# A change to a kernel

A Trainium2 kernel in raw Bass. Each change is traced through the code before it is run; then its result is given, and at the end why.

## The inputs

From the reference program:

~~~python
kernel_name = 'mk_decoder_preln_d4_seqx_r8_54ed21'
~~~

The reference program's inputs, by name, type and shape:

~~~text
x: float32 [4, 256, 256]
ctx_2048: float32 [4, 256, 256]
L0_attn_Wq: float32 [256, 512]
L0_attn_Wk: float32 [256, 256]
L0_attn_Wv: float32 [256, 256]
L0_attn_Wo: float32 [512, 256]
L0_ffn_up_kernel: float32 [256, 1024]
L0_ffn_up_bias: float32 [1024]
L0_ffn_down_kernel: float32 [1024, 256]
L0_ffn_down_bias: float32 [256]
L1_attn_ln1_g: float32 [256]
L1_attn_ln1_b: float32 [256]
L1_attn_ln2_g: float32 [256]
L1_attn_ln2_b: float32 [256]
L1_attn_tm_w: float32 [256]
L1_attn_tm_u: float32 [256]
L1_attn_tm_mu_r: float32 [256]
L1_attn_tm_mu_k: float32 [256]
L1_attn_tm_mu_v: float32 [256]
L1_attn_tm_Wr: float32 [256, 256]
L1_attn_tm_Wk: float32 [256, 256]
L1_attn_tm_Wv: float32 [256, 256]
L1_attn_tm_Wout: float32 [256, 256]
L1_attn_cm_mu_r: float32 [256]
L1_attn_cm_mu_k: float32 [256]
L1_attn_cm_Wr: float32 [256, 256]
L1_attn_cm_Wk: float32 [256, 256]
L1_attn_cm_Wv: float32 [256, 256]
L1_xattn_gamma: float32 []
L1_ffn_down_w: float32 [256, 128]
L1_ffn_down_b: float32 [128]
L1_ffn_up_w: float32 [128, 256]
L1_ffn_up_b: float32 [256]
L1_ffn_router_w: float32 [256, 8]
L1_ffn_router_b: float32 [8]
L1_ffn_shared_w1: float32 [128, 128]
L1_ffn_shared_b1: float32 [128]
L1_ffn_shared_w2: float32 [128, 128]
L1_ffn_shared_b2: float32 [128]
L1_ffn_core_w: float32 [256, 256]
L1_ffn_core_b: float32 [256]
L1_ffn_e0_w1: float32 [128, 128]
L1_ffn_e0_b1: float32 [128]
L1_ffn_e0_w2: float32 [128, 128]
L1_ffn_e0_b2: float32 [128]
L1_ffn_e1_w1: float32 [128, 256]
L1_ffn_e1_b1: float32 [256]
L1_ffn_e1_w2: float32 [256, 128]
L1_ffn_e1_b2: float32 [128]
L1_ffn_e2_w1: float32 [128, 384]
L1_ffn_e2_b1: float32 [384]
L1_ffn_e2_w2: float32 [384, 128]
L1_ffn_e2_b2: float32 [128]
L1_ffn_e3_w1: float32 [128, 512]
L1_ffn_e3_b1: float32 [512]
L1_ffn_e3_w2: float32 [512, 128]
L1_ffn_e3_b2: float32 [128]
L1_ffn_e4_w1: float32 [128, 128]
L1_ffn_e4_b1: float32 [128]
L1_ffn_e4_w2: float32 [128, 128]
L1_ffn_e4_b2: float32 [128]
L1_ffn_e5_w1: float32 [128, 256]
L1_ffn_e5_b1: float32 [256]
L1_ffn_e5_w2: float32 [256, 128]
L1_ffn_e5_b2: float32 [128]
L1_ffn_e6_w1: float32 [128, 384]
L1_ffn_e6_b1: float32 [384]
L1_ffn_e6_w2: float32 [384, 128]
L1_ffn_e6_b2: float32 [128]
L1_ffn_e7_w1: float32 [128, 512]
L1_ffn_e7_b1: float32 [512]
L1_ffn_e7_w2: float32 [512, 128]
L1_ffn_e7_b2: float32 [128]
L2_attn_wq: float32 [256, 256]
L2_attn_wk: float32 [256, 64]
L2_attn_wv: float32 [256, 64]
L2_attn_wo: float32 [256, 256]
L2_ffn_router_w: float32 [16, 256]
L2_ffn_w_gate: float32 [16, 256, 176]
L2_ffn_w_up: float32 [16, 256, 176]
L2_ffn_w_down: float32 [16, 176, 256]
L2_ffn_sh_gate: float32 [256, 704]
L2_ffn_sh_up: float32 [256, 704]
L2_ffn_sh_down: float32 [704, 256]
L2_ffn_sh_gate_w: float32 [256, 1]
L3_attn_wq: float32 [256, 256]
L3_attn_wk: float32 [256, 64]
L3_attn_wv: float32 [256, 64]
L3_attn_wo: float32 [256, 256]
L3_xattn_w: float32 [256]
L3_xattn_u: float32 [256]
L3_ffn_W_up: float32 [1024, 256]
L3_ffn_W_gate: float32 [1024, 256]
L3_ffn_W_down: float32 [256, 1024]
~~~

## The kernel

This version passes the check below. Parts that the changes do not touch are left out, as marked.

~~~python
from contextlib import ExitStack
import numpy as np
import concourse.bass as bass
from concourse import mybir
F32 = mybir.dt.float32
BF16 = mybir.dt.bfloat16
U32 = mybir.dt.uint32
ALU = mybir.AluOpType
ACT = mybir.ActivationFunctionType
AX = mybir.AxisListType.X
P = 128
B, T, D = 4, 256, 256
TT = B * T // P
KD = D // P
CH = 512
NCH = B * T // CH
# ... lines 17 to 41 left out
PARTS_Q = (0, 0, 1, 0, 1, 2, 1, 2)
PARTS_K = (0, 1, 0, 2, 1, 0, 2, 1)
NSTACK = {8: 8, 16: 6}
def columns(sizes):
    at, n = {}, 0
    for name, size in sizes.items():
        at[name] = (n, size)
# ... lines 49 to 53 left out
V_AT, V_N = columns(V_SIZES)
R_AT, R_N = columns(R_SIZES)
RING2 = 4
RINGG = 2
# ... lines 58 to 61 left out
C_AT, C_N = columns(C_SIZES)
# ... lines 63 to 65 left out
        at, n = C_AT[name]
# ... lines 67 to 71 left out
    for hd, paired in ((32, False), (8, True), (16, False)):
# ... lines 73 to 80 left out
        rows = np.zeros((P, r, 4))
# ... lines 82 to 96 left out
def build_decoder(nc, x, ctx, wa, wb, wl, w2f, vec, rowv, const, out):
    es = ExitStack()
    def sb(name, shape, dt=F32):
        return es.enter_context(nc.sbuf_tensor(name, shape, dt))
    def sem(name):
        return es.enter_context(nc.semaphore(name))
    X = sb("X", [P, TT, D])
    H = sb("H", [P, TT, D])
    HT = sb("HT", [P, KD, B * T])
    CX = sb("CX", [P, TT, D])
    CXT = sb("CXT", [P, KD, B * T])
    WA = sb("WA", [P, A_N])
    VEC = sb("VEC", [P, V_N])
# ... lines 110 to 115 left out
    PS = es.enter_context(nc.psum_tensor("PS", [P, 8, 512], F32))
    gate_rows = nc.dram_tensor("gate_rows", [E2 + 1, B * T], F32, kind="Internal").ap()
    q_parts, k_parts = (nc.dram_tensor(x, [3, D, B * T], BF16, kind="Internal").ap() for x in ("q_parts", "k_parts"))
    xq_parts, xk_parts = (nc.dram_tensor(x, [3, TT * P, D], BF16, kind="Internal").ap() for x in ("xq_parts", "xk_parts"))
    def part(store, at, name, k=None):
# ... lines 121 to 126 left out
    vv = lambda name: part(VEC, V_AT, name)
# ... lines 128 to 141 left out
    S = {n: sem(n) for n in names}
    done = dict.fromkeys(names, 0)
    def link(eng, ins, name):
        done[name] += 1
        ins.then_inc(S[name], 1)
        eng.wait_ge(S[name], done[name])
# ... lines 148 to 166 left out
            def _(dve):
                dve.tensor_copy(identb[:], ident)
                dve.tensor_scalar(maskb[:], cst("tril"), -1.0, -NEG, ALU.add, ALU.mult)
            @block.tensor
            def _(pe):
                pe.wait_ge(S["ctx_in"], 16)
                for g in range(TT // 2):
                    for k in range(KD):
                        for j in range(2):
                            last = pe.transpose(PS[:, g, k * 256 + j * P:k * 256 + (j + 1) * P],
                                                CX[:, 2 * g + j, k * P:(k + 1) * P], ident)
                    last.then_inc(S["ctx_turned"], 1)
            @block.scalar
            def _(act):
                for g in range(TT // 2):
                    act.wait_ge(S["ctx_turned"], g + 1)
                    act.activation(CXT[:, :, g * 256:(g + 1) * 256],
                                   PS[:, g, :].rearrange("p (k n) -> p k n", k=KD), ACT.Copy)
    def layernorm(src, dst, dstT=None, gain=None, shift=None, first=False, rows=None, pre=None, split=None):
        with ExitStack() as st:
# ... lines 187 to 189 left out
            std = st.enter_context(nc.sbuf_tensor("std" + tag, [P, TT], F32))
# ... lines 191 to 194 left out
            with nc.Block() as block:
# ... lines 196 to 253 left out
                if split is not None:
                    @block.gpsimd
                    def _(pool):
# ... lines 257 to 260 left out
                        for g in range(NG + 1):
                            if g < NG:
                                pool.wait_ge(S["part_h"], d["part_h"] + g + 1)
                                pool.tensor_tensor(split[1][:, g], dst[:, 2 * g:2 * g + 2, :], split[0][:, g, 0], ALU.subtract
                                                   ).then_inc(S["rest"], 1)
# ... lines 266 to 268 left out
                    def _(sp):
                        for g in range(NG):
                            split[2](sp, g, d)
# ... lines 272 to 298 left out
    def add_product(dst):
        def pre(dve, g):
            v = dst[:, 2 * g:2 * g + 2, :]
            link(dve, dve.tensor_tensor(v, v, PS[:, 2 * g:2 * g + 2, 0:D], ALU.add), "dve_chain")
        return pre
# ... lines 304 to 307 left out
            link(dve, dve.tensor_tensor(v, ps, v, ALU.add), "dve_chain")
# ... lines 309 to 311 left out
    def attention(hd, units, causal, scale, q_of, k_of, v_of, out_of, softcap=None, gamma=None,
# ... lines 313 to 318 left out
        with ExitStack() as st:
# ... lines 320 to 325 left out
            PR = tmp("PR", [P, 2, 2, 512])
            PT = tmp("PT", [P, 2, 2, 512])
# ... lines 328 to 350 left out
            with nc.Block() as block:
                if stack is not None:
                    @block.sync
                    def _(sp):
                        stack[3](sp)
                @block.gpsimd
                def _(pool):
# ... lines 358 to 365 left out
                    def batch(bb, last):
                        for u in range(units):
# ... lines 368 to 372 left out
                            pool.tensor_copy(QS[:, u % 2, :], q_of(bb, u)).then_inc(S["q_staged"], 1)
# ... lines 374 to 466 left out
                def _(dve):
                    dve.nop().then_inc(S["copied_a"], 1)
                    dve.nop().then_inc(S["heads_out"], 2)
                    def maxima(bb, i):
                        G = bb * NU + i
                        pr = i % 2
                        if softcap is not None:
                            dve.wait_ge(S["bias"], G + (1 + d["bias"]))
# ... lines 475 to 488 left out
                        dve.tensor_scalar(NB[:, pr], MX[:, pr], -scale, None, ALU.mult).then_inc(S["bias"], 1)
# ... lines 490 to 494 left out
                    def normalise(bb, u):
# ... lines 496 to 506 left out
                        ins.then_inc(S["heads_out"], 1)
# ... lines 508 to 527 left out
                def _(act):
                    act.nop().then_inc(S["copied_b"], 1)
                    act.nop().then_inc(S["exps"], 2)
                    def exps(bb, i):
# ... lines 532 to 534 left out
                        if softcap is not None:
                            act.wait_ge(S["scores"], G + (1 + 2 * npair + d["scores"]))
                            for m in range(2):
                                n = P * (m + 1) if causal else T
                                v = PR[:, pr, :, m * T:m * T + n]
                                ins = act.activation(v, PS[:, 2 * pr:2 * pr + 2, m * T:m * T + n], ACT.Tanh, scale=scale / softcap)
                                if m == 1:
                                    ins.then_inc(S["exps"], 1)
                            act.wait_ge(S["exps"], G + (3 + d["exps"]))
                            for m in range(2):
                                n = P * (m + 1) if causal else T
                                v = PR[:, pr, :, m * T:m * T + n]
                                ins = act.activation(v, v, ACT.Exp, scale=softcap)
                            ins.then_inc(S["bias"], 1)
                            return
                        act.wait_ge(S["bias"], G + (1 + d["bias"]))
                        for h in range(2):
                            for m in range(2):
                                n = P * (m + 1) if causal else T
                                ins = act.activation(PR[:, pr, h, m * T:m * T + n], PS[:, 2 * pr + h, m * T:m * T + n],
                                                     ACT.Exp, bias=NB[:, pr, 2 * h + m:2 * h + m + 1], scale=scale)
                        ins.then_inc(S["exps"], 1)
# ... lines 557 to 578 left out
    def project(w, nq, hd, QT, KT, V, arrived=None, split=None, first=None):
# ... lines 580 to 583 left out
        work = [(w["q"], w["qp"], QT, j, c) for j in range(nq) for c in range(NCH)]
        work += [(w["k"], w["kp"], KT, j, c) for j in range(2) for c in range(NCH)]
        if split is not None:
            work = [(a, ap, to, j, c) for c in range(NCH) for (a, ap, to, j, c2) in work if c2 == c]
        NW = len(work) // NCH
        with ExitStack() as st:
            tag = str(nc.next_id())
            if split is not None:
                SPL = st.enter_context(nc.sbuf_tensor("SPL" + tag, [P, NW, 3, CH], BF16))
            RC = st.enter_context(nc.sbuf_tensor("RC" + tag, [P, 2, CH], F32))
            RS = st.enter_context(nc.sbuf_tensor("RS" + tag, [P, 2, CH], F32))
            ROT, REST = RC, RS
            with nc.Block() as block:
                @block.tensor
                def _(pe):
                    if arrived is not None:
                        pe.wait_ge(*arrived)
# ... lines 601 to 616 left out
                def _(dve):
                    if first is not None:
                        first(dve)
                    for n, (_, _, dst, j, c) in enumerate(work):
                        dve.wait_ge(S["proj"], d["proj"] + n + 1)
                        if split is not None and n >= 2:
                            dve.wait_ge(S["part_l"], d["part_l"] + n - 1)
# ... lines 624 to 629 left out
                        if split is None:
                            dve.tensor_tensor(dst[:, j, c * CH:(c + 1) * CH], RC[:, n % 2], RS[:, n % 2], ALU.add)
                        else:
                            dve.tensor_tensor(ROT[:, n % 2], RC[:, n % 2], RS[:, n % 2], ALU.add).then_inc(S["rope_sum"], 1)
                if split is not None:
                    @block.gpsimd
                    def _(pool):
                        for n in range(len(work)):
                            spl = SPL[:, n % NW]
                            pool.wait_ge(S["rope_sum"], d["rope_sum"] + n + 1)
                            pool.wait_ge(S["part_h"], d["part_h"] + n + 1)
                            pool.tensor_tensor(REST[:, n % 2], ROT[:, n % 2], spl[:, 0], ALU.subtract).then_inc(S["rest"], 1)
                            pool.wait_ge(S["part_m"], d["part_m"] + n + 1)
# ... lines 643 to 659 stand in the diff
        done["proj"] += len(work)
        done["rope_cos"] += len(work)
        done["rope_sin"] += len(work)
        done["v_proj"] += TT
        done["v_out"] += TT
        if split is not None:
            for name in ("rope_sum", "part_h", "rest", "part_m", "part_l"):
                done[name] += len(work)
    def fetch_parts(sp, hd, dst, src, order, name):
        for base in range(2 if hd == 8 else 1):
            for j in range(NSTACK[hd]):
# ... lines 671 to 680 stand in the diff
            SK = s2.enter_context(nc.sbuf_tensor(f"SK{layer}", [P, nbase, 4, B * T], BF16))
            rows = nbase * NSTACK[hd] * hd
            at0 = dict(done)
            NR = nbase * NSTACK[hd] * 2 * 16
            def fetch(sp, c):
                cs = slice(c * CH, (c + 1) * CH)
                if hd == 8:
                    half = lambda a, which, u: a[which, u * P:(u + 1) * P, cs]
                    q_src = lambda which, u: half(q_parts, which, u).rearrange("(a d) t -> d a t", d=hd)
                    k_src = lambda which, u: half(k_parts, which, u).rearrange("(s r d) t -> d s r t", r=r, d=hd)[:, :, 0]
                else:
                    q_src = lambda which, base: q_parts[which, :, cs].rearrange("(a d) t -> d a t", d=hd)
# ... lines 693 to 713 stand in the diff
            def arrivals(bb):
                c = bb * T // CH if isinstance(bb, int) else 1
                return [(f"stacked{c}", at0[f"stacked{c}"] + NR)]
            per = nq // 2
            def queries(b, u, s, quad, lo, n):
                blk = s * r + quad if hd == 8 else (4 * u + s) * r + quad
                return SQ[0:rows, blk, bass.ds(b * T + lo, n)]
            def keys(b, u, s, quad, lo, n):
                a = SK[0:rows, u, s] if hd == 8 else SK[0:rows, 0, 2 * u + s // 2]
                return a[:, bass.ds(b * T + lo, n)]
            attention(hd, nq, True, scale, q_of=None, k_of=None,
                      v_of=lambda b, u, n: V[:, 2 * b + n, (u // per) * P:(u // per + 1) * P],
                      out_of=lambda b, u: (QT[:, u, bass.ds(b * T, T)], None),
# ... lines 727 to 733 stand in the diff
            QT = st.enter_context(nc.sbuf_tensor(f"QT{layer}", [P, nq, B * T], F32))
            KT = st.enter_context(nc.sbuf_tensor(f"KT{layer}", [P, 2, B * T], F32))
            V = st.enter_context(nc.sbuf_tensor(f"V{layer}", [P, TT, D], F32))
            project(w, nq, hd, QT, KT, V, arrived)
            per = nq // 2
            attention(hd, nq, True, scale,
                      q_of=lambda b, u: QT[:, u, bass.ds(b * T, T)],
                      k_of=lambda b, u: KT[:, u // per, bass.ds(b * T, T)],
# ... lines 742 to 747 stand in the diff
                  k_of=lambda b, u: CX[:, 2 * b + u, :],
                  v_of=lambda b, u, n: CXT[:, n, bass.ds((2 * b + u) * P, P)],
                  out_of=lambda b, u: (X[:, 2 * b + u, :], True), gamma=gamma)
    def quantise_fp4():
        raw = WA[:, A_AT["upT0"][0]:A_AT["upT0"][0] + 4096]
        n = 2048
        tag = str(nc.next_id())
        with ExitStack() as st:
            def tmp(name, shape, dt=F32):
                return st.enter_context(nc.sbuf_tensor(name + tag, shape, dt))
            AB, SG, LO, HI = (tmp(x, [P, n]) for x in ("AB", "SG", "LO", "HI"))
            am, pw, iv = (tmp(x, [P, n // 32]) for x in ("am", "pw", "iv"))
            grp = lambda a: a[:].rearrange("p (g w) -> p g w", w=32)
            wide = lambda a: a[:].rearrange("p (g w) -> p g w", w=1).to_broadcast([P, n // 32, 32])
            d = dict(done)
            with nc.Block() as block:
                @block.scalar
                def _(act):
# ... lines 766 to 770 left out
                    for g in range(8):
                        act.wait_ge(S["turned"], d["turned"] + g + 1)
                        if g < 4:
                            k, f = g // 2, 4 * (g % 2)
                            dst = wA("up0", KD)[:, k, f * P:(f + 4) * P]
# ... lines 776 to 801 left out
                @block.tensor
                def _(pe):
                    upT, dnT = wA("upT0", 8), wA("dnT0", KD)
                    for g in range(8):
                        pe.wait_ge(S["dve_mark"], d["dve_mark"] + 1 + g // 4)
                        for j in range(4):
                            if g < 4:
                                src = upT[:, 4 * (g % 2) + j, (g // 2) * P:(g // 2 + 1) * P]
                            else:
                                f = 2 * (g - 4) + j // 2
                                src = dnT[:, j % 2, f * P:(f + 1) * P]
                            last = pe.transpose(PS[:, g, j * P:(j + 1) * P], src, ident)
                        last.then_inc(S["turned"], 1)
# ... lines 815 to 821 stand in the diff
        with ExitStack() as st:
            def tmp(name, shape, dt=F32):
                return st.enter_context(nc.sbuf_tensor(name + tag, shape, dt))
            AO = tmp("AO", [P, NCH, CH])
            MO = tmp("MO", [P, NCH, CH])
            HO = tmp("HO", [P, NCH, CH])
            with nc.Block() as block:
                if load is not None:
                    @block.sync
                    def _(sp):
                        load(sp, d)
# ... lines 833 to 839 stand in the diff
                            pe.wait_ge(S[name], d[name] + NCH * (i - 1) + c + 1)
                        for half, w in enumerate((up, gate) if two else (up,)):
                            for k in range(KD):
                                last = pe.matmul(PS[:, 2 * c + half, :], w(i, k), HT[:, k, c * CH:(c + 1) * CH],
                                                 start=k == 0, stop=k == KD - 1)
                        last.then_inc(S["up_ps"], 1)
                    def go_down(i, c):
                        src, name = (HO, "pool_mark") if gates is not None else (MO, "mult_out") if two else (AO, "act_out")
                        pe.wait_ge(S[name], d[name] + NCH * i + c + 1)
                        for j in range(TPC):
                            t = c * TPC + j
                            last = pe.matmul(PS[:, 4 + t // 2, (t % 2) * D:(t % 2 + 1) * D], src[:, c, j * P:(j + 1) * P],
                                             down(i), start=i == 0 and t % 2 == 0, stop=i == n - 1,
                                             skip_group_check=True)
                        last.then_inc(S["down_ps"], 1)
                    for c in range(NCH):
                        go_up(0, c)
                    for i in range(n):
                        for c in range(NCH):
# ... lines 859 to 862 left out
                def _(act):
                    for i in range(n):
                        for c in range(NCH):
                            act.wait_ge(S["up_ps"], d["up_ps"] + NCH * i + c + 1)
                            if i >= 1:
                                name = "mult_out" if two else "down_ps"
                                act.wait_ge(S[name], d[name] + NCH * (i - 1) + c + 1)
                            if two:
                                ins = act.activation(AO[:, c], PS[:, 2 * c, :], ACT.Silu,
                                                     scale=1.0 if scales is None else scales[:, 0:1])
                            else:
                                ins = act.activation(AO[:, c], PS[:, 2 * c, :], ACT.Gelu_apprx_tanh, bias=bias[:, i:i + 1])
                            ins.then_inc(S["act_out"], 1)
                if two:
                    @block.vector
                    def _(dve):
                        for i in range(n):
                            for c in range(NCH):
                                dve.wait_ge(S["act_out"], d["act_out"] + NCH * i + c + 1)
                                if i >= 1:
                                    name = "pool_mark" if gates is not None else "down_ps"
                                    dve.wait_ge(S[name], d[name] + NCH * (i - 1) + c + 1)
                                if scales is None:
                                    ins = dve.tensor_tensor(MO[:, c], PS[:, 2 * c + 1, :], AO[:, c], ALU.mult)
                                else:
# ... lines 888 to 893 stand in the diff
                        row = rv("b_dn0").rearrange("p (a n) -> p a n", a=1).to_broadcast([P, TT, D])
                        pool.tensor_tensor(X[:], X[:], row, ALU.add).then_inc(S["pool_mark"], 1)
                if gates is not None:
                    @block.gpsimd
                    def _(pool):
                        for i in range(n):
                            for c in range(NCH):
                                pool.wait_ge(S["mult_out"], d["mult_out"] + NCH * i + c + 1)
                                if c == 0:
                                    pool.wait_ge(S[f"g_slot{i % RINGG}"], 32 * (i // RINGG + 1))
                                if i >= 1:
                                    pool.wait_ge(S["down_ps"], d["down_ps"] + NCH * (i - 1) + c + 1)
                                pool.tensor_tensor(HO[:, c], MO[:, c], gates(i)[:, c * CH:(c + 1) * CH],
                                                   ALU.mult).then_inc(S["pool_mark"], 1)
            for name, k in (("up_ps", NCH * n), ("down_ps", NCH * n), ("act_out", NCH * n),
                            ("mult_out", NCH * n if two else 0),
                            ("pool_mark", NCH * n if gates is not None else 1 if bias is not None else 0)):
                done[name] += k
    def mixing():
        tag = str(nc.next_id())
        st = ExitStack()
        def tmp(name, shape, dt=F32):
            return st.enter_context(nc.sbuf_tensor(name + tag, shape, dt))
# ... lines 917 to 920 left out
        RR = tmp("RR", [P, KD, B * T])
# ... lines 922 to 946 left out
            def _(dve):
                dve.memset(AP_[:, :, :, 0:1], 0.0)
                dve.tensor_scalar(us[:], vv("u"), -float(np.log(1e-8)), None, ALU.add)
        layernorm(H, N, to_padded, vv("ln1_g"), vv("ln1_b"))
        d = dict(done)
        with nc.Block() as block:
            @block.vector
            def _(dve):
                link(dve, dve.tensor_tensor(DF[:], cur, prev, ALU.subtract), "dve_chain")
                for n, mu in enumerate(("mu_r", "mu_k", "mu_v")):
                    mix(dve, d, n, mu)
                for m, (j, c) in enumerate(halves):
                    dve.wait_ge(S["act_out"], d["act_out"] + NHV + m + 1)
                    link(dve, dve.tensor_tensor(piece(RR, j, c), piece(RR, j, c), piece(EK, j, c), ALU.mult), "dve_chain")
                for m, (j, c) in enumerate(halves):
                    dve.wait_ge(S["up_ps"], d["up_ps"] + 2 * NHV + m + 1)
                    dve.tensor_tensor(piece(RR, j, c), piece(RR, j, c), PS[:, m, :], ALU.mult)
            @block.tensor
            def _(pe):
                products(pe, d, 0, wA("wr", KD), 0)
                products(pe, d, 1, wA("wk", KD), 4)
                products(pe, d, 2, wA("wv", KD), 0, "act_out")
            @block.scalar
            def _(act):
                for n in range(2):
                    for m, (j, c) in enumerate(halves):
                        act.wait_ge(S["up_ps"], d["up_ps"] + n * NHV + m + 1)
                        act.activation(piece((RR, EK)[n], j, c), PS[:, 4 * n + m, :], ACT.Sigmoid,
                                       **({"bias": us[:, j:j + 1]} if n else {})).then_inc(S["act_out"], 1)
# ... lines 976 to 978 left out
        layernorm(H, N, to_padded, vv("ln2_g"), vv("ln2_b"), pre=add_product(H),
                  rows=(lambda k, t: RR[:, k, t * P:(t + 1) * P], lambda k: wA("wout", KD)[:, k, :], KD))
# ... lines 981 to 983 left out
            def _(dve):
                link(dve, dve.tensor_tensor(DF[:], cur, prev, ALU.subtract), "dve_chain")
                for n, mu in enumerate(("cmu_k", "cmu_r")):
                    mix(dve, d, n, mu)
                for m, (j, c) in enumerate(halves):
                    dve.wait_ge(S["act_out"], d["act_out"] + m + 1)
                    dve.tensor_tensor(piece(EK, j, c), piece(EK, j, c), PS[:, m, :], ALU.mult)
            @block.tensor
            def _(pe):
                products(pe, d, 0, wA("ck", KD), 0)
                pe.wait_ge(S["dve_mark"], d["dve_mark"] + 2 * KD)
                for t in range(TT):
                    for k in range(KD):
                        last = pe.matmul(PS[:, 4 + t // 2, (t % 2) * D:(t % 2 + 1) * D], flat(XM[:, 1, k])[:, t * P:(t + 1) * P],
                                         wA("cr", KD)[:, k, :], start=k == 0, stop=k == KD - 1)
                    if t % 2:
                        last.then_inc(S["up_ps"], 1)
            @block.scalar
            def _(act):
                for m, (j, c) in enumerate(halves):
                    act.wait_ge(S["up_ps"], d["up_ps"] + m + 1)
                    act.activation(piece(EK, j, c), PS[:, m, :], ACT.Relu).then_inc(S["act_out"], 1)
                for g in range(TT // 2):
                    act.wait_ge(S["up_ps"], d["up_ps"] + NHV + g + 1)
                    act.activation(N[:, 2 * g:2 * g + 2, :], PS[:, 4 + g, :].rearrange("p (t n) -> p t n", t=2), ACT.Sigmoid)
# ... lines 1009 to 1018 left out
    def route(E, extra, weights, logits_of, gates_of, G, GT):
# ... lines 1020 to 1022 left out
        with ExitStack() as st:
# ... lines 1024 to 1029 left out
            with nc.Block() as block:
                @block.tensor
                def _(pe):
                    for t in range(TT):
                        for k in range(KD):
                            last = pe.matmul(PS[:, 0, t * EW:(t + 1) * EW], HT[:, k, t * P:(t + 1) * P], weights[:, k, :],
                                             start=k == 0, stop=k == KD - 1)
                    last.then_inc(S["pe_mark"], 1)
                    pe.wait_ge(S["gates"], d["gates"] + 1)
                    for t in range(TT):
                        last = pe.transpose(PS[0:EW, 1 + t // 4, (t % 4) * P:(t % 4 + 1) * P], G[:, t, :], ident)
                    last.then_inc(S["turned"], 1)
                @block.scalar
                def _(act):
                    act.wait_ge(S["dve_mark"], d["dve_mark"] + 1)
                    act.activation(PRB[:], PRB[:], ACT.Exp).then_inc(S["act_mark"], 1)
                    if extra:
                        ps = PS[:, 0, 0:TT * EW].rearrange("p (t e) -> p t e", e=EW)
                        act.activation(G[:, :, E:EW], ps[:, :, E:EW], ACT.Sigmoid).then_inc(S["act_mark"], 1)
                    else:
                        act.wait_ge(S["dve_mark"], d["dve_mark"] + 2)
                        act.activation(LG[:], LG[:], ACT.Exp).then_inc(S["act_mark"], 1)
                @block.vector
                def _(dve):
# ... lines 1054 to 1058 left out
                    dve.tensor_tensor(PRB[:], LG[:], wide(r1), ALU.subtract).then_inc(S["dve_mark"], 1)
# ... lines 1060 to 1080 left out
    def experts1():
# ... lines 1082 to 1084 left out
        with ExitStack() as st:
# ... lines 1086 to 1094 left out
            HA = tmp("HA", [P, 4, CH])
            HB = tmp("HB", [P, 4, CH])
# ... lines 1097 to 1102 left out
            def gates_of(dve, L, PRB, RK, LG, r1, r2, wide, d):
                L(dve.tensor_reduce(r2[:], PRB[:], AX, ALU.max))
                dve.tensor_tensor(LG[:], PRB[:], wide(r2), ALU.subtract).then_inc(S["dve_mark"], 1)
# ... lines 1106 to 1109 left out
                dve.tensor_tensor(G[:], LG[:], wide(r2), ALU.mult).then_inc(S["gates"], 1)
# ... lines 1111 to 1114 left out
            with nc.Block() as block:
                @block.sync
                def _(sp):
                    sp.dma_start(gate_rows[0:E1, :], GT[0:E1, :]).then_inc(S["gates_sent"], 16)
                    sp.wait_ge(S["gates_sent"], d["gates_sent"] + 16)
                    sp.dma_start(GB[:], gate_rows[0:E1, :].rearrange("(a e) n -> a e n", a=1).to_broadcast([P, E1, B * T])
                                 ).then_inc(S["gates_back"], 16)
                @block.tensor
                def _(pe):
# ... lines 1124 to 1128 left out
                    def go_up(n):
# ... lines 1130 to 1133 left out
                        pe.matmul(PS[:, n % 2, :], w, GH[:, c * CH:(c + 1) * CH], start=True, stop=True).then_inc(S["up_ps"], 1)
# ... lines 1135 to 1164 left out
                def _(act):
                    for c in range(NCH):
                        act.wait_ge(S["proj"], d["proj"] + c + 1)
                        act.activation(GH[:, c * CH:(c + 1) * CH], PS[:, 2 + c, :], ACT.Gelu,
                                       bias=vv("b_down1")).then_inc(S["act_mark"], 1)
                    act.activation(gb1[:], vv("b1"), ACT.Gelu).then_inc(S["act_mark"], 1)
                    act.activation(GX, HT[:], ACT.Gelu).then_inc(S["act_mark"], 1)
                    for n, (f, c) in enumerate(work):
# ... lines 1173 to 1176 left out
                        act.activation(HA[:, n % 4, :], PS[:, n % 2, :], ACT.Gelu, bias=b).then_inc(S["act_out"], 1)
                @block.gpsimd
                def _(pool):
                    for i, name in enumerate(("b_up1", "b_core")):
                        row = rv(name).rearrange("p (a n) -> p a n", a=1).to_broadcast([P, TT, D])
                        if i:
                            pool.wait_ge(S["pool_mark"], d["pool_mark"] + 1)
                        pool.tensor_tensor(X[:], X[:], row, ALU.add).then_inc(S["pool_mark"], 1)
                @block.vector
                def _(dve):
# ... lines 1187 to 1189 left out
                    for n, (f, c) in enumerate(work):
# ... lines 1191 to 1198 left out
                        ins.then_inc(S["mult_out"], 1)
# ... lines 1200 to 1203 left out
                    dve.wait_ge(S["down_ps"], d["down_ps"] + len(work))
# ... lines 1205 to 1207 left out
                    for t in range(TT):
                        dve.wait_ge(S["o_proj"], d["o_proj"] + t + 1)
                        dve.tensor_tensor(X[:, t, :], X[:, t, :], PS[:, t % 4, 0:D], ALU.add).then_inc(S["x_added"], 1)
# ... lines 1211 to 1214 left out
    def experts2():
        tag = str(nc.next_id())
        with ExitStack() as st:
# ... lines 1218 to 1222 left out
            GR = tmp("GR", [P, RINGG, B * T])
            def logits_of(dve, L, LG, ps):
                L(dve.tensor_copy(LG[:], ps))
            def gates_of(dve, L, PRB, RK, LG, r1, r2, wide, d):
# ... lines 1227 to 1231 left out
                dve.tensor_tensor(G[:, :, 0:E2], LG[:], wide(r2), ALU.mult).then_inc(S["gates"], 1)
            route(E2, 1, wL("router2", KD), logits_of, gates_of, G, GT)
            def load(sp, d):
                sp.dma_start(gate_rows[:, :], GT[0:E2 + 1, :]).then_inc(S["gates_sent"], 16)
                def weights(i):
                    if i >= RING2:
                        sp.wait_ge(S["down_ps"], d["down_ps"] + NCH * (i - RING2 + 1))
                    sp.dma_start(W2[:, i % RING2, :], w2f[i]).then_inc(S[f"w_slot{i % RING2}"], 16)
                def gates(i):
                    if i >= RINGG:
                        sp.wait_ge(S["pool_mark"], d["pool_mark"] + NCH * (i - RINGG + 1))
# ... lines 1243 to 1254 left out
            mlp(NI2, up=lambda i, k: chunk(i, 0)[:, k * P:(k + 1) * P], gate=lambda i, k: chunk(i, 1)[:, k * P:(k + 1) * P],
                down=lambda i: chunk(i, 2), mode="silu", load=load, gates=lambda i: GR[:, i % RINGG, :])
            done["gates_sent"] += 16
    def wkv_scan():
# ... lines 1259 to 1261 left out
        with ExitStack() as st:
            def tmp(name, shape, dt=F32):
                return st.enter_context(nc.sbuf_tensor(name + tag, shape, dt))
            O, PN, QN = (tmp(x, [P, NS, T + 1]) for x in ("O", "PN", "QN"))
            A2, E2_, EV, A1 = (tmp(x, [P, NS, T]) for x in ("A2", "E2", "EV", "A1"))
            K = HT[:].rearrange("p k (b t) -> p (k b) t", t=T)
            V = CXT[:].rearrange("p k (b t) -> p (k b) t", t=T)
# ... lines 1269 to 1271 left out
            with nc.Block() as block:
                @block.vector
                def _(dve):
# ... lines 1275 to 1278 left out
                    for s in range(NS):
                        k = s // B
                        ins = dve.tensor_tensor_scan(O[:, s, 1:T + 1], w[:, k:k + 1].to_broadcast([P, T]), K[:, s, :], -1e38,
                                                     ALU.add, ALU.max)
                    L(ins)
                    dve.tensor_tensor(E2_[:], K, new(O), ALU.subtract).then_inc(S["dve_mark"], 1)
                    for k in range(KD):
                        ins = dve.scalar_tensor_tensor(half(A2, k), half(old(O), k), w[:, k:k + 1], half(new(O), k),
                                                       ALU.add, ALU.subtract)
                    ins.then_inc(S["dve_mark"], 1)
# ... lines 1289 to 1291 left out
                    for s in range(NS):
                        dve.tensor_tensor_scan(PN[:, s, 1:T + 1], A2[:, s, :], EV[:, s, :], 0.0, ALU.mult, ALU.add)
                        ins = dve.tensor_tensor_scan(QN[:, s, 1:T + 1], A2[:, s, :], E2_[:, s, :], 0.0, ALU.mult, ALU.add)
                    L(ins)
                    for k in range(KD):
                        ins = dve.scalar_tensor_tensor(half(EV, k), half(K, k), u[:, k:k + 1], half(old(O), k), ALU.add, ALU.max)
                    L(ins)
                    dve.tensor_tensor(A1[:], old(O), EV[:], ALU.subtract).then_inc(S["dve_mark"], 1)
                    for k in range(KD):
                        ins = dve.scalar_tensor_tensor(half(E2_, k), half(K, k), u[:, k:k + 1], half(EV, k), ALU.add, ALU.subtract)
                    ins.then_inc(S["dve_mark"], 1)
# ... lines 1303 to 1316 left out
                def _(act):
                    for n, a in enumerate((E2_, A2, A1, E2_)):
                        act.wait_ge(S["dve_mark"], d["dve_mark"] + n + 1)
                        act.activation(a[:], a[:], ACT.Exp).then_inc(S["act_mark"], 1)
                @block.tensor
                def _(pe):
                    pe.wait_ge(S["dve_mark"], d["dve_mark"] + 5)
                    for g in range(TT // 2):
                        for j in range(2):
                            for k in range(KD):
                                last = pe.transpose(PS[:, g, j * D + k * P:j * D + (k + 1) * P],
                                                    A2[:, k * B + g, j * P:(j + 1) * P], ident)
                        last.then_inc(S["turned"], 1)
# ... lines 1330 to 1332 left out
    def ternary(SC):
        d = dict(done)
        tag = str(nc.next_id())
        with ExitStack() as st:
            def tmp(name, shape, dt=F32):
                return st.enter_context(nc.sbuf_tensor(name + tag, shape, dt))
# ... lines 1339 to 1342 left out
            with nc.Block() as block:
                @block.scalar
                def _(act):
                    for j, w in enumerate(mats):
                        if j == 0:
                            act.wait_ge(S["late_in"], 16)
                        if j == 2:
                            act.wait_ge(S["dve_mark"], d["dve_mark"] + 1)
                        act.activation(AB[:, j % 2], w, ACT.Abs).then_inc(S["act_mark"], 1)
                @block.tensor
                def _(pe):
                    pe.wait_ge(S["dve_mark"], d["dve_mark"] + 3)
                    pe.matmul(PS[:, 0, 0:3], cst("ones"), rs[:, 0:3], start=True, stop=True).then_inc(S["pe_mark"], 1)
                @block.vector
                def _(dve):
                    L = lambda ins: link(dve, ins, "dve_chain")
                    for j in range(3):
                        dve.wait_ge(S["act_mark"], d["act_mark"] + j + 1)
                        dve.tensor_reduce(rs[:, j:j + 1], AB[:, j % 2], AX, ALU.add).then_inc(S["dve_mark"], 1)
                    dve.wait_ge(S["dve_mark"], d["dve_mark"] + 3)
                    dve.wait_ge(S["pe_mark"], d["pe_mark"] + 1)
                    L(dve.tensor_scalar(SC[:, 0:3], PS[:, 0, 0:3], 1.0 / (F3 * D), 1e-8, ALU.mult, ALU.add))
                    L(dve.tensor_scalar(th[:, 0, 0:3], SC[:, 0:3], 0.5, None, ALU.mult))
                    L(dve.tensor_scalar(th[:, 1, 0:3], SC[:, 0:3], -0.5, None, ALU.mult))
                    for j, w in enumerate(mats):
                        L(dve.tensor_scalar(AB[:, 0], w, th[:, 1, j:j + 1], None, ALU.is_lt))
                        L(dve.scalar_tensor_tensor(w, w, th[:, 0, j:j + 1], AB[:, 0], ALU.is_gt, ALU.subtract))
            done["act_mark"] += 3
            done["dve_mark"] += 3
            done["pe_mark"] += 1
    load_all()
# ... lines 1374 to 1379 stand in the diff
                                  "v": wA("v0", KD), "o": wA("o0", 4)}, 4, 32, D ** -0.5, softcap=50.0,
                              arrived=(S["a_in"], 16))
        finish(*left)
        turn_context()
        cross_attention(32)
        quantise_fp4()
        layernorm(X, H, to_HT)
        up0 = wA("up0", KD)
        dn0 = wA("dn0", 8)
        with nc.Block() as block:
# ... lines 1390 to 1397 stand in the diff
            @block.sync
            def _(sp):
                sp.dma_start(WA[:, 0:L_N], wl).then_inc(S["late_in"], 16)
        cross_attention(32, gamma=rv("gamma"))
        layernorm(X, H, to_HT)
        experts1()
        wb_store.close()
# ... lines 1405 to 1412 stand in the diff
        left = stacked_attention(3, {"q": wL("q3", KD), "qp": wL("qp3", KD), "k": wL("k3", KD), "kp": wL("kp3", KD),
                                  "v": wL("v3", KD), "o": wL("o3", KD)}, 2, 16, 0.25)
        finish(*left, dstT=to_HT)
        wkv_scan()
        SC = sb("SC", [P, 4])
        ternary(SC)
        layernorm(X, H, to_HT)
        up3, gate3, dn3 = wL("up3", KD), wL("gate3", KD), wL("dn3", 8)
        mlp(F3 // P, up=lambda i, k: up3[:, k, i * P:(i + 1) * P], gate=lambda i, k: gate3[:, k, i * P:(i + 1) * P],
            down=lambda i: dn3[:, i, :], mode="silu", scales=SC)
        with nc.Block() as block:
            @block.vector
            def _(dve):
                for g in range(TT // 2):
                    v = X[:, 2 * g:2 * g + 2, :]
                    ps = PS[:, 4 + g, :].rearrange("p (t n) -> p t n", t=2)
                    dve.scalar_tensor_tensor(v, ps, SC[:, 2:3], v, ALU.mult, ALU.add).then_inc(S["x_added"], 1)
            @block.sync
            def _(sp):
                half = TT // 2
                for h in range(2):
                    sp.wait_ge(S["x_added"], done["x_added"] + 2 * (h + 1))
                    sp.dma_start(tok(out)[:, h * half:(h + 1) * half, :], X[:, h * half:(h + 1) * half, :]
                                 ).then_inc(S["out_done"], 16)
                sp.wait_ge(S["out_done"], 32)
# ... lines 1438 to 1449 left out
def gqa(wq, wk, wv, wo, hd, group, paired):
    if hd == 32:
        order = [2 * (4 * kb + s) + r for kb in range(2) for r in range(2) for s in range(4)]
# ... lines 1453 to 1458 left out
def layout(i):
# ... lines 1460 to 1474 left out
    gate, up = wide(n["L2_ffn_w_gate"], n["L2_ffn_sh_gate"]), wide(n["L2_ffn_w_up"], n["L2_ffn_sh_up"])
    down = np.concatenate([n["L2_ffn_w_down"].reshape(-1, D), n["L2_ffn_sh_down"], np.zeros((pad, D), np.float32)])
# ... lines 1477 to 1498 left out
~~~

## The check

Each version is built for the chip and then run in the instruction-level simulator with its race detector on. The run must end, and the outputs must be finite and agree with the reference within bounds. A version can fail by a data race, a semaphore race, a deadlock, NaN or inf, wrong values, a read of memory that it has not written, or a refusal by the build. The simulator fills memory that was never written with NaN and refuses most reads of bytes that still belong to an earlier tile.

## Change 1, to the kernel above

~~~diff
--- before.py
+++ after.py
@@ -643,17 +643,21 @@
                             pool.tensor_tensor(spl[:, 2], REST[:, n % 2], spl[:, 1], ALU.subtract).then_inc(S["part_l"], 1)
                     @block.sync
                     def _(sp):
-                        split(sp, SPL, d)
+                        split[1](sp, d)
                 @block.scalar
                 def _(act):
                     for n in range(len(work) if split is not None else 0):
                         spl = SPL[:, n % NW]
+                        if n:
+                            split[0](act, SPL, d, n - 1)
                         if n >= NW:
                             act.wait_ge(S["parts_out"], d["parts_out"] + 16 * NW)
                         act.wait_ge(S["rope_sum"], d["rope_sum"] + n + 1)
                         act.activation(spl[:, 0], ROT[:, n % 2], ACT.Copy).then_inc(S["part_h"], 1)
                         act.wait_ge(S["rest"], d["rest"] + n + 1)
                         act.activation(spl[:, 1], REST[:, n % 2], ACT.Copy).then_inc(S["part_m"], 1)
+                    if split is not None:
+                        split[0](act, SPL, d, len(work) - 1)
                     for t in range(TT):
                         act.wait_ge(S["v_proj"], d["v_proj"] + t + 1)
                         act.activation(V[:, t, :], PS[:, 4 + t % 2, 0:D], ACT.Copy).then_inc(S["v_out"], 1)
@@ -671,10 +675,9 @@
                 at = 64 * base + hd * j
                 sp.dma_start(dst(base)[at:at + hd], src(order[j], base)).then_inc(S[name], 16)
     def stacked_attention(layer, w, nq, hd, scale, arrived=None):
-        st = ExitStack()
-        QT = st.enter_context(nc.sbuf_tensor(f"QT{layer}", [P, nq, B * T], F32))
-        V = st.enter_context(nc.sbuf_tensor(f"V{layer}", [P, TT, D], F32))
+        QT = HT
         with ExitStack() as s2:
+            V = s2.enter_context(nc.sbuf_tensor(f"V{layer}", [P, TT, D], F32))
             r = 32 // hd
             nbase = 2 if hd == 8 else 1
             SQ = s2.enter_context(nc.sbuf_tensor(f"SQ{layer}", [P, D // hd // nbase, B * T], BF16))
@@ -693,21 +696,21 @@
                     k_src = lambda which, base: k_parts[which, :, cs].rearrange("(a b d) t -> d a b t", a=4, d=hd)[:, :, 0]
                 fetch_parts(sp, hd, lambda u: SK[:, u, :, cs], k_src, PARTS_K, f"stacked{c}")
                 fetch_parts(sp, hd, lambda u: SQ[:, :, cs], q_src, PARTS_Q, f"stacked{c}")
-            def split(sp, SPL, d):
-                NW = nq + 2
-                for c in range(NCH):
-                    for n in range(NW):
-                        dst, j = (q_parts, n) if n < nq else (k_parts, n - nq)
-                        sp.wait_ge(S["part_l"], d["part_l"] + c * NW + n + 1)
-                        sp.dma_start(dst[:, j * P:(j + 1) * P, c * CH:(c + 1) * CH].rearrange("a p t -> p a t"), SPL[:, n]
-                                     ).then_inc(S["parts_out"], 16)
-                    sp.wait_ge(S["parts_out"], d["parts_out"] + 16 * NW * (c + 1))
-                    if c == 0:
-                        fetch(sp, 0)
+            NW = nq + 2
+            def send(act, SPL, d, n):
+                c, j = n // NW, n % NW
+                dst, j2 = (q_parts, j) if j < nq else (k_parts, j - nq)
+                act.wait_ge(S["part_l"], d["part_l"] + n + 1)
+                act.dma_start(dst[:, j2 * P:(j2 + 1) * P, c * CH:(c + 1) * CH].rearrange("a p t -> p a t"), SPL[:, j]
+                              ).then_inc(S["parts_out"], 16)
+            def split(sp, d):
+                sp.wait_ge(S["parts_out"], d["parts_out"] + 16 * NW)
+                fetch(sp, 0)
+                sp.wait_ge(S["parts_out"], d["parts_out"] + 16 * NW * NCH)
             def zeros(dve):
                 dve.memset(SK[64:128, 0], 0.0)
                 dve.memset(SK[0:64, 1], 0.0)
-            project(w, nq, hd, QT, None, V, arrived, split, zeros if hd == 8 else None)
+            project(w, nq, hd, None, None, V, arrived, (send, split), zeros if hd == 8 else None)
             done["parts_out"] += 16 * NCH * (nq + 2)
             def rest(sp):
                 fetch(sp, 1)
@@ -727,7 +730,7 @@
                       stack=(queries, keys, arrivals, rest))
             for c in range(NCH):
                 done[f"stacked{c}"] += NR
-        return st, add_product(X), (lambda k, t: QT[:, k, t * P:(t + 1) * P], lambda k: w["o"][:, k, :], nq)
+        return ExitStack(), add_product(X), (lambda k, t: QT[:, k, t * P:(t + 1) * P], lambda k: w["o"][:, k, :], nq)
     def self_attention(layer, w, nq, hd, scale, softcap=None, arrived=None):
         st = ExitStack()
         if True:
@@ -742,6 +745,15 @@
                       v_of=lambda b, u, n: V[:, 2 * b + n, (u // per) * P:(u // per + 1) * P],
                       out_of=lambda b, u: (QT[:, u, bass.ds(b * T, T)], None), softcap=softcap)
         return st, add_product(X), (lambda k, t: QT[:, k, t * P:(t + 1) * P], lambda k: w["o"][:, k, :], nq)
+    def stacked_cross(hd, SQ, SK, after):
+        r = 32 // hd
+        rows = NSTACK[hd] * hd
+        at = lambda a: a[0:rows].rearrange("p n c -> p (n c)")
+        head = lambda b, u, s, q, lo, n: bass.ds(((2 * b + u) * 8 + s * r + q) * D + lo, n)
+        attention(hd, 2, False, float(hd) ** -0.5, q_of=None, k_of=None,
+                  v_of=lambda b, u, n: CXT[:, n, bass.ds((2 * b + u) * P, P)],
+                  out_of=lambda b, u: (X[:, 2 * b + u, :], True),
+                  stack=(lambda *a: at(SQ)[:, head(*a)], lambda *a: at(SK)[:, head(*a)], *after))
     def cross_attention(hd, gamma=None):
         attention(hd, 2, False, float(hd) ** -0.5,
                   q_of=lambda b, u: H[:, 2 * b + u, :],
@@ -815,7 +827,7 @@
             done["act_mark"] += 4
             done["dve_mark"] += 2
             done["turned"] += 8
-    def mlp(n, up, gate, down, mode, bias=None, scales=None, load=None, gates=None):
+    def mlp(n, up, gate, down, mode, bias=None, scales=None, load=None, gates=None, beside=None):
         two = mode == "silu"
         d = dict(done)
         tag = str(nc.next_id())
@@ -833,7 +845,7 @@
                 @block.tensor
                 def _(pe):
                     def go_up(i, c):
-                        if load is not None and c == 0:
+                        if gates is not None and c == 0:
                             pe.wait_ge(S[f"w_slot{i % RING2}"], 16 * (i // RING2 + 1))
                         if i >= 1:
                             name = "mult_out" if two else "act_out"
@@ -888,6 +900,10 @@
                                     ins = dve.scalar_tensor_tensor(MO[:, c], PS[:, 2 * c + 1, :], scales[:, 1:2],
                                                                    AO[:, c], ALU.mult, ALU.mult)
                                 ins.then_inc(S["mult_out"], 1)
+                if beside is not None:
+                    @block.vector
+                    def _(dve):
+                        beside(dve)
                 if bias is not None:
                     @block.gpsimd
                     def _(pool):
@@ -1374,6 +1390,58 @@
     def finish(st, pre, rows, **norm):
         layernorm(X, H, pre=pre, rows=rows, **norm)
         st.close()
+    def cross16(left):
+        hd = 16
+        NR = 16 * NSTACK[hd]
+        with ExitStack() as cs:
+            SQ, SK = (cs.enter_context(nc.sbuf_tensor(x, [P, TT * P // hd, D], BF16)) for x in ("SQX", "SKX"))
+            at0 = dict(done)
+            def fetch(sp, g, dst, src, order):
+                blk = slice(g * 2 * P // hd, (g + 1) * 2 * P // hd)
+                fetch_parts(sp, hd, lambda _: dst[:, blk],
+                            lambda which, _: src[which, g * 2 * P:(g + 1) * 2 * P, :].rearrange("(a d) c -> d a c", d=hd),
+                            order, f"stacked{g}")
+            with ExitStack() as ss:
+                SPL = ss.enter_context(nc.sbuf_tensor("SPLX", [P, TT // 2, 3, 2, D], BF16))
+                REST = CX[:].rearrange("p (g t) d -> p g t d", t=2)
+                def send(sp, g, d):
+                    fetch(sp, g, SK, xk_parts, PARTS_K)
+                    sp.wait_ge(S["part_l"], d["part_l"] + g + 1)
+                    for t in range(2):
+                        sp.dma_start(xq_parts[:, (2 * g + t) * P:(2 * g + t + 1) * P, :].rearrange("a p c -> p a c"),
+                                     SPL[:, g, :, t]).then_inc(S["parts_out"], 16)
+                    if g == TT // 2 - 1:
+                        sp.wait_ge(S["parts_out"], d["parts_out"] + 16 * TT)
+                        fetch(sp, 0, SQ, xq_parts, PARTS_Q)
+                st, pre, rows = left
+                layernorm(X, H, pre=pre, rows=rows, split=(SPL, REST, send))
+                done["parts_out"] += 16 * TT
+            st.close()
+            def rest(sp):
+                for g in range(1, TT // 2):
+                    fetch(sp, g, SQ, xq_parts, PARTS_Q)
+            def arrivals(bb):
+                batches = [bb] if isinstance(bb, int) else range(2, B)
+                return [(f"stacked{g}", at0[f"stacked{g}"] + 2 * NR) for g in batches]
+            stacked_cross(hd, SQ, SK, (arrivals, rest))
+            for g in range(TT // 2):
+                done[f"stacked{g}"] += 2 * NR
+    def context_parts():
+        st = ExitStack()
+        SPL = st.enter_context(nc.sbuf_tensor("SPLC", [P, 3, TT, D], BF16))
+        REST = st.enter_context(nc.sbuf_tensor("RESTC", [P, TT, D], F32))
+        def vector(dve):
+            L = lambda ins: link(dve, ins, "dve_chain")
+            L(dve.tensor_copy(SPL[:, 0], CX[:]))
+            L(dve.tensor_tensor(REST[:], CX[:], SPL[:, 0], ALU.subtract))
+            L(dve.tensor_copy(SPL[:, 1], REST[:]))
+            dve.tensor_tensor(SPL[:, 2], REST[:], SPL[:, 1], ALU.subtract).then_inc(S["part_l"], 1)
+        def sync(sp, d):
+            sp.wait_ge(S["part_l"], d["part_l"] + 1)
+            for k in range(3):
+                sp.dma_start(xk_parts[k].rearrange("(t p) c -> p t c", p=P), SPL[:, k]).then_inc(S["parts_out"], 16)
+            sp.wait_ge(S["parts_out"], d["parts_out"] + 48)
+        return st, vector, sync
     def layers():
         layernorm(X, H, to_HT, first=True)
         left = self_attention(0, {"q": wA("q0", KD), "qp": wA("qp0", KD), "k": wA("k0", KD), "kp": wA("kp0", KD),
@@ -1390,8 +1458,12 @@
             @block.gpsimd
             def _(pool):
                 pool.wait_ge(S["b_in"], 64)
+        st, vector, sync = context_parts()
         mlp(F0 // P, up=lambda i, k: up0[:, k, i * P:(i + 1) * P], gate=None, down=lambda i: dn0[:, i, :], mode="gelu",
-            bias=vv("b_up0"))
+            bias=vv("b_up0"), load=sync, beside=vector)
+        st.close()
+        done["part_l"] += 1
+        done["parts_out"] += 48
         layernorm(X, H, pre=add_sums())
         finish(*mixing())
         with nc.Block() as block:
@@ -1405,8 +1477,7 @@
         layernorm(X, H, to_HT)
         left = stacked_attention(2, {"q": wL("q2", KD), "qp": wL("qp2", KD), "k": wL("k2", KD), "kp": wL("kp2", KD),
                                   "v": wL("v2", KD), "o": wL("o2", KD)}, 2, 8, 8 ** -0.5, arrived=(S["late_in"], 16))
-        finish(*left)
-        cross_attention(16)
+        cross16(left)
         layernorm(X, H, to_HT)
         experts2()
         layernorm(X, H, to_HT, pre=add_sums())
~~~

### Trace

1. Hunks in order.
- `project`: the part DMAs move from SP to ACT (`split[0]`), and SP keeps `split[1]`. Semaphores `parts_out`, `part_l`; buffer `SPL`.
- `stacked_attention`: `QT = HT`, `V` moves into `s2`, and `send`/`split` are rewritten.
- The returned stack is empty.
- `stacked_cross` is new and reads `SQ`, `SK`, `CXT`, `X`.
- `mlp` gains `beside`, and its `w_slot` wait is keyed on `gates`.
- `cross16` adds `SQX`, `SKX`, `SPLX`, uses `CX` as REST, and uses `xq_parts`, `xk_parts`, `stacked0..3`.
- `context_parts` adds `SPLC` and `RESTC`.
- `layers` runs `context_parts` inside the first `mlp` and `cross16` in layer 2.

2. ACT order in `project`, NW=4, eight items. Trip 0 writes `spl[:,0]`, waits `rest`, writes `spl[:,1]`. Trip 1 first runs `send(...,0)`, which waits `part_l` d+1. That increment comes from Pool's third subtraction of item 0, behind `part_m` d+1, which ACT has already raised. DVE needs `part_l` d+n-1 only for n>=2. No cycle. The last send (7) follows the loop, so all eight are issued.

3. Does the DMA read finished bytes? ACT queue order alone would not show it. Pool waited on `part_h` and `part_m` before the subtraction that raises `part_l`, and ACT waits on `part_l`, so all three parts have completed.

4. Reuse of SPL: trip 4 issues send(3), then waits `parts_out` d+64. Exactly four DMAs are issued by then, so 64 means all four are full. Partial counts from DMA 4 cannot help, since it is issued only after that wait. SP's wait for d+64 is met by the same four, and its last wait is 16\*4\*2=128, equal to the `done` increment. The Trainium skill warns about two in-flight DMAs sharing one semaphore; here ACT's wait in trip 4 and SP's last wait equal the full sum issued, and DMA 4 and later ones are issued only after ACT's wait in trip 4, so no partial count can pass these waits.

5. DRAM order: `fetch(sp, 0)` reads columns 0..511 after the four c=0 writes. Items 4..7 write columns 512..1023. `fetch(sp,1)` comes in the next block, after SP waited for 128. Item order q0,q1,k0,k1 matches `j < nq`.

6. `QT = HT`: shapes are [P,2,1024] for both, with nq=2=KD. `project` reads HT as matmul input and its block ends before attention writes `QT`. With split, the printed dst use is in the unsplit branch only; lines 624 to 629 are left out. Stacked attention takes SQ, SK and V, not HT, in the printed closures.

7. Layer 3 uses `finish(*left, dstT=to_HT)`: the norm now writes HT while the output product reads it. Does a write overtake a read? `rows` reads `QT[:, k, t * P:(t + 1) * P]`. The new HT columns of group g depend on `add_product`, which takes `PS[:, 2 * g:2 * g + 2, 0:D]`, the products of both token tiles of that group. PE completes matmuls in program order, so those reads of HT are over. Other groups have other columns, if `to_HT` writes per group as its use suggests; its body is left out.

8. `V` closes with `s2`. Its readers are in `attention`, inside `s2`. The output product needs only HT and `w["o"]`.

9. `context_parts` in the first `mlp`: mode "gelu" makes `two` false, so there is no other vector body. DVE chains copy, subtract, copy through `link`, then raises `part_l` once. SP waits d+1, sends three DMAs and waits d+48. Shapes are [P,8,256] on both sides, no cast. CX is still the loaded context. Pool's bias add writes X only. `done` rises by 1 and 48. SP starts with part_l unraised in this block, so only the DVE increment meets it.

10. The `w_slot` wait: `experts2` passes gates and keeps it; layer 0 passes `load` without gates and must skip it, which the new condition does.

11. Space. SPLC 12288 + RESTC 8192 + AO, MO, HO 12288 = 32768 bytes. `quantise_fp4` just before holds four tiles of 8192 plus 768 = 33536, so this fits. In `cross16`, SQX and SKX are 64\*256\*2 = 32768 each; with SPLX 12288 that is 77824 plus norm temporaries. The passing layer-2 `project` held QT 8192, V 8192, SQ 32768, SK 16384, SPL 12288, RC and RS 8192: 86016. During attention, 65536 in the new code equals the old 8192+8192+49152, with the shared temporaries on top. The left-out temporaries keep the total from being closed exactly.

12. `cross16` norm: `split=(SPL, REST, send)` fits `split[1][:, g]`, `split[0][:, g, 0]` and `split[2](sp, g, d)`; operands are [P,2,256]. REST overwrites CX. Later readers of CX? Both `cross_attention(32)` calls are earlier, and `context_parts` ran in layer 0; `stacked_cross` takes V from CXT. `turn_context` and its transposes are also earlier. No printed reader remains.

13. `send`: K fetch for g reads `xk_parts`, whose writes SP awaited in step 9. Query parts: two DMAs per g after `part_l` g+1, eight in all, and at g=3 SP waits 16\*8=128 before fetching SQ g=0. SPLX then frees with all its reads done. The remaining query fetches run in `rest`.

14. `stacked{g}` counts: each fetch has six DMAs of 16, 96 = NR; K and Q make 192 = 2\*NR, which `arrivals` awaits in full. For a register batch it waits g=2 and 3. The batch loop lies in left-out lines, but the self form maps such a batch to c=1, batches 2 and 3, which agrees. The `names` list is left out too, so `stacked2` and `stacked3` cannot be checked; the tensors `xq_parts` and `xk_parts` and the split arm are already in place.

15. Indices: group g covers 256 rows = 16 blocks of 16 rows. Tile 2b+u starts at block (2b+u)\*8, and s\*2+q covers 0..7, the row order of the former `H[:, 2 * b + u, :]`. Last block 63 ends at column 16384 = 64\*256. Rows used: 6\*16 = 96, all written; partitions 96..127 are never read. Pairs PARTS_Q/PARTS_K in six slots: 00,01,10,02,11,20, the same products as the layer-3 self attention.

16. DMA legality: bf16 on both sides, from SP and ACT, plain copies; partitions stay in dim 0 on the SBUF side.

17. Weighing: no fault on the printed lines. The riskiest new access is the write of HT during the layer-3 output product, closed by `dve.tensor_tensor(v, v, PS[:, 2 * g:2 * g + 2, 0:D], ALU.add)` standing between the read and the write. What remains is in left-out lines: semaphore names, batch loop, norm temporaries. The forecast is that it passes.

Verdict before the run: it passes the check (chance of passing: 82 in 100).

### Result

The version passed the check.

## Why change 1 passed

A near version deadlocked:

~~~text
DeadlockException: Deadlock detected!
simulate(): machine quiescent with 44 timeline(s) still parked — deadlock:
  core 0 I-5635: parked on SemWait { wait: SyncWait { sync_type: semaphore, id: 140, ant_name: Some("v_out"), wait_mode: sem_ge_imm, wait_value: Some(9), wait_reg: None }, receive_overhead_ns: 29 }
  core 0 I-5698: parked on SemWait { wait: SyncWait { sync_type: semaphore, id: 162, ant_name: Some("part_l"), wait_mode: sem_ge_imm, wait_value: Some(6), wait_reg: None }, receive_overhead_ns: 7 }
[cut]
~~~

From that version to this one:

~~~diff
--- before.py
+++ after.py
@@ -649,4 +649,6 @@
                     for n in range(len(work) if split is not None else 0):
                         spl = SPL[:, n % NW]
+                        if n:
+                            split[0](act, SPL, d, n - 1)
                         if n >= NW:
                             act.wait_ge(S["parts_out"], d["parts_out"] + 16 * NW)
@@ -655,6 +657,4 @@
                         act.wait_ge(S["rest"], d["rest"] + n + 1)
                         act.activation(spl[:, 1], REST[:, n % 2], ACT.Copy).then_inc(S["part_m"], 1)
-                        if n:
-                            split[0](act, SPL, d, n - 1)
                     if split is not None:
                         split[0](act, SPL, d, len(work) - 1)
~~~

The place most easily broken is ACT's double role in `project`: it issues the part DMAs and also waits for them before reusing `SPL`. With NW = 4, trip n = 4 waits for `d["parts_out"] + 16 * NW`, that is d+64, which takes the DMAs of items 0 to 3. In the passing version `split[0](act, SPL, d, n - 1)` stands before that wait, so trip 4 issues item 3 first and the count can reach d+64. No partial count helps, since item 4 is sent in trip 5.

In the near version the call stood at the end of the trip. Before trip 4's wait only items 0, 1 and 2 had been sent, which gives d+48, and the send of item 3 lay behind the wait on the same queue. The ACT park is in the cut part or not printed. The two printed parks fit. `context_parts` leaves `part_l` at 1, four finished items make it 5, and DVE at n = 6 needs 6. ACT never reaches the V copies, so `v_out` stays at 8 from layer 0, and the wait for 9, likely PE's, hangs.

The deciding rule comes from the code: an in-order queue must issue, ahead of its own next wait, every DMA of its own that this wait counts.

On a chip. No chip run of this version is shown, and a pass in the simulator leaves that open.

The trace in hindsight. The forecast was right. Step 4 decided it: trip 4 "first runs send(3), then waits `parts_out` d+64", and 4 * 16 = 64. That is exactly the order the near version reversed. Step 2 closed the other possible cycle, through `part_l`. One detail of step 2 is false: it calls the subtraction that raises `part_l` Pool's third, but the code has two per item, and `part_l` comes from the second; the argument does not change. Step 17 named the HT write as the riskiest access, while the near run shows how thin the margin of step 4 was. Steps 6, 7, 11 and 14 leaned on left-out lines: the rest of `project`, the body of `to_HT`, the temporaries, the semaphore names and the batch loop. The pass settles those for the build and the simulator: space suffices, `stacked2` and `stacked3` exist, and no race on HT was found.

To carry over. When DMA issue moves onto an engine that also waits for those DMAs to free a buffer, count how many have been issued at the first reuse wait; the send of the last one counted must stand before that wait in the queue.
